# Rebalancing of hit-mask production between the Scalar and Vector engines, and moving the true-logit arithmetic ahead of the last tile

A Trainium2 kernel in raw Bass, reviewed for correctness before it was run.

## The reference

~~~python
import numpy as np
import jax
import jax.numpy as jnp
def _softmax(x, axis=-1):
    return jax.nn.softmax(x, axis=axis)
def _gelu(x):
    return jax.nn.gelu(x, approximate=True)
def _silu(x):
    return jax.nn.silu(x)
def _sigmoid(x):
    return jax.nn.sigmoid(x)
def _layernorm(x, axis=-1, eps=1e-05):
    m = jnp.mean(x, axis=axis, keepdims=True)
    v = jnp.var(x, axis=axis, keepdims=True)
    return (x - m) / jnp.sqrt(v + eps)
def _scatter_add(tgt, idx, src, axis=0):
    return tgt.at[idx].add(src)
def _segment_sum(src, seg, n):
    return jax.ops.segment_sum(src, seg, n)
kernel_name = 'mk_rec_standalone_d1_rec_r8_748985'
def setup_inputs(seed: int=0):
    np.random.seed(seed)
    _w = jnp.asarray
    def _rec_inputs():
        import jax
        import jax.numpy as jnp
        _rk = jax.random.key(seed)
        r_movie_id = jax.random.randint(jax.random.fold_in(_rk, 1), (2048, 1), 145, 999883, jnp.int32)
        r_target_movie_id = jax.random.randint(jax.random.fold_in(_rk, 2), (2048, 1), 238, 999973, jnp.int32)
        return (r_movie_id, r_target_movie_id)
    r_movie_id, r_target_movie_id = _rec_inputs()
    def _L0_rec_setup():
        import jax, jax.numpy as jnp
        import numpy as np
        VOCAB = 125000
        EMBED = 64
        BATCH = 1024
        NUM_SAMPLED = 1024
        NEG_INF = -1000000000.0
        def _log_uniform_expected_count(ids, num_sampled, range_max):
            idsf = ids.astype(jnp.float32)
            p = (jnp.log(idsf + 2.0) - jnp.log(idsf + 1.0)) / jnp.log(float(range_max) + 1.0)
            return -jnp.expm1(num_sampled * jnp.log1p(-p))
        key = jax.random.key(seed)
        k1, k2, k3, k4, k5, k6 = jax.random.split(key, 6)
        movie_id = jax.random.randint(k1, (BATCH, 1), 0, VOCAB, dtype=jnp.int32)
        target_movie_id = jax.random.randint(k2, (BATCH, 1), 0, VOCAB, dtype=jnp.int32)
        sampled_ids = jax.random.randint(k3, (NUM_SAMPLED,), 0, VOCAB, dtype=jnp.int32)
        front_emb = jax.random.normal(k4, (VOCAB, EMBED), dtype=jnp.float32) * 0.05
        after_emb = jax.random.normal(k5, (VOCAB, EMBED), dtype=jnp.float32) * 0.05
        after_bias = jax.random.normal(k6, (VOCAB,), dtype=jnp.float32) * 0.05
        return {'movie_id': movie_id, 'target_movie_id': target_movie_id, 'sampled_ids': sampled_ids, 'front_emb': front_emb, 'after_emb': after_emb, 'after_bias': after_bias}
    _L0_rec_all = _L0_rec_setup()
    _L0_rec_in = {k: v for k, v in _L0_rec_all.items() if k in ('sampled_ids', 'front_emb', 'after_emb', 'after_bias')}
    del _L0_rec_all
    return {'r_movie_id': r_movie_id, 'r_target_movie_id': r_target_movie_id, 'L0_rec_sampled_ids': _L0_rec_in['sampled_ids'], 'L0_rec_front_emb': _L0_rec_in['front_emb'], 'L0_rec_after_emb': _L0_rec_in['after_emb'], 'L0_rec_after_bias': _L0_rec_in['after_bias']}
def reference(r_movie_id, r_target_movie_id, L0_rec_sampled_ids, L0_rec_front_emb, L0_rec_after_emb, L0_rec_after_bias):
    import jax
    import jax.numpy as jnp
    def _L0_rec_ref(movie_id, target_movie_id, sampled_ids, front_emb, after_emb, after_bias):
        import jax, jax.numpy as jnp
        import numpy as np
        VOCAB = 125000
        EMBED = 64
        BATCH = 1024
        NUM_SAMPLED = 1024
        NEG_INF = -1000000000.0
        def _log_uniform_expected_count(ids, num_sampled, range_max):
            idsf = ids.astype(jnp.float32)
            p = (jnp.log(idsf + 2.0) - jnp.log(idsf + 1.0)) / jnp.log(float(range_max) + 1.0)
            return -jnp.expm1(num_sampled * jnp.log1p(-p))
        inputs = front_emb[movie_id[:, 0]]
        labels = target_movie_id[:, 0]
        true_w = after_emb[labels]
        true_b = after_bias[labels]
        samp_w = after_emb[sampled_ids]
        samp_b = after_bias[sampled_ids]
        true_logits = jnp.sum(inputs * true_w, axis=-1) + true_b
        sampled_logits = jnp.einsum('bd,sd->bs', inputs, samp_w) + samp_b
        true_logits = true_logits - jnp.log(_log_uniform_expected_count(labels, NUM_SAMPLED, VOCAB))
        sampled_logits = sampled_logits - jnp.log(_log_uniform_expected_count(sampled_ids, NUM_SAMPLED, VOCAB))[None, :]
        hits = sampled_ids[None, :] == labels[:, None]
        sampled_logits = jnp.where(hits, sampled_logits + NEG_INF, sampled_logits)
        logits = jnp.concatenate([true_logits[:, None], sampled_logits], axis=1)
        loss = jax.nn.logsumexp(logits, axis=1) - logits[:, 0]
        return loss
    y = _L0_rec_ref(r_movie_id, r_target_movie_id, L0_rec_sampled_ids, L0_rec_front_emb, L0_rec_after_emb, L0_rec_after_bias)
    return y
_drawn_inputs = setup_inputs
def setup_inputs(seed=0):
    import zlib
    import numpy as np
    out = dict(_drawn_inputs(seed))
    spreads = {}
    factors = {'L0_rec_front_emb': 8.0, 'L0_rec_after_emb': 8.0, 'L0_rec_after_bias': 7.005}
    for name, (base, spread) in spreads.items():
        noise = np.random.default_rng([zlib.crc32(name.encode()), seed]).standard_normal(out[name].shape)
        drawn = base * np.exp(spread * noise) if base else spread * noise
        out[name] = jnp.asarray(drawn.astype(out[name].dtype))
    for name, factor in factors.items():
        out[name] = (out[name] * factor).astype(out[name].dtype)
    return out
~~~

## The kernel before

This version passed the check below.

~~~python
import math
import numpy as np
import concourse.bass as bass
from concourse import mybir
from concourse.alu_op_type import AluOpType as ALU
from contextlib import ExitStack
P = 128
VOCAB = 125000
EMBED = 64
AUG = EMBED + 1
SAMPLES = 1024
BATCH = 2048
SAMPLE_TILES = SAMPLES // P
TILES = BATCH // P
NEG_INF = -1e9
SLOTS = 3
X_GROUPS = [(0, 1), (1, 2)] + [(t, t + 2) for t in range(2, TILES, 2)]
ACT_MASKS = (0, 2, 4, 6, 8, 10, 11, 13, 15)
QUARTERS = 4
GROUP = 4
BANK = 512
CORR = SAMPLE_TILES + TILES
SQRT_HALF = 0.70710677
LOG_P = (0.070376836, -0.1151461, 0.116769984)
LOG_Q = (-0.12420141, 0.14249323, -0.16668057)
LOG_R = (0.20000714, -0.24999994, 0.3333333)
LN2_LOW, LN2_HIGH = -0.00021219444, 0.6933594
def log_uniform_loss(nc, ids, sample_row, front, after, out):
    f32, i32 = mybir.dt.float32, mybir.dt.int32
    ACT = mybir.ActivationFunctionType
    AX = mybir.AxisListType
    ctx = ExitStack()
    with ctx:
        def sb(name, shape, dt=f32):
            return ctx.enter_context(nc.sbuf_tensor(name, shape, dt))
        def sem(name):
            return ctx.enter_context(nc.semaphore(name))
        LAB = SAMPLE_TILES
        MOV = SAMPLE_TILES + TILES
        COLS = MOV + TILES
        id_cols = sb("id_cols", [P, COLS], i32)
        wrap = sb("wrap", [P, COLS])
        wrapped = sb("wrapped", [P, COLS])
        rows = sb("rows", [P, COLS], i32)
        label = sb("label", [P, TILES])
        neg_label = sb("neg_label", [P, TILES])
        sample_ids = sb("sample_ids", [P, SAMPLES], i32)
        ident = sb("ident", [P, P])
        big = sb("big", [P, 1])
        ln_big = sb("ln_big", [P, 1])
        w_rows = sb("w_rows", [P, SAMPLE_TILES, AUG])
        x_rows = sb("x_rows", [P, TILES, AUG])
        t_rows = sb("t_rows", [P, TILES, AUG])
        f32r = mybir.dt.float32r
        wT_high = sb("wT_high", [P, SAMPLES], f32r)
        wT_low = sb("wT_low", [P, SAMPLES], f32r)
        xT = sb("xT", [P, BATCH // P * P], f32r)
        b_cols = sb("b_cols", [P, SAMPLE_TILES])
        b_split = sb("b_split", [P, SAMPLE_TILES, 2], f32r)
        b_parts = sb("b_parts", [P, SAMPLES], f32r)
        ones = sb("ones", [P, P], f32r)
        masks = sb("masks", [P, TILES, SAMPLES])
        prod = sb("prod", [P, TILES, AUG])
        x12 = sb("x12", [P, 2 * CORR])
        expo = sb("expo", [P, 2 * CORR], i32)
        mant_i = sb("mant_i", [P, 2 * CORR], i32)
        small = sb("small", [P, 2 * CORR])
        expf = sb("expf", [P, 2 * CORR])
        mk = sb("mk", [P, 2 * CORR])
        r = sb("r", [P, 2 * CORR])
        r2 = sb("r2", [P, 2 * CORR])
        r3 = sb("r3", [P, 2 * CORR])
        pa = sb("pa", [P, 2 * CORR])
        pq = sb("pq", [P, 2 * CORR])
        pr = sb("pr", [P, 2 * CORR])
        half = sb("half", [P, 2 * CORR])
        logs = sb("logs", [P, 2 * CORR])
        diff = sb("diff", [P, CORR])
        tt = sb("tt", [P, CORR])
        ser = sb("ser", [P, CORR])
        et = sb("et", [P, CORR])
        quot = sb("quot", [P, CORR])
        sel = sb("sel", [P, CORR], i32)
        neg_id = sb("neg_id", [P, CORR])
        log_count = sb("log_count", [P, CORR])
        row_max = sb("row_max", [P, 2, TILES])
        sums = sb("sums", [P, TILES])
        dots = sb("dots", [P, TILES])
        top = sb("top", [P, TILES])
        shifted = sb("shifted", [P, 2, TILES])
        weights = sb("weights", [P, 2, TILES])
        total = sb("total", [P, TILES])
        log_total = sb("log_total", [P, TILES])
        loss = sb("loss", [P, TILES])
        psum = ctx.enter_context(nc.psum_tensor("psum", [P, 8, BANK], f32))
        def logits(t):
            return psum[:, 2 * (t % SLOTS):2 * (t % SLOTS) + 2, :].rearrange("p a n -> p (a n)")
        def x_bank(g):
            return 2 * SLOTS + g % 2
        def x_arrived(g):
            return sum(16 * (b - a) for a, b in X_GROUPS[g % 2:g + 1:2])
        def x_cols(g):
            a, b = X_GROUPS[g]
            return slice(a * P, b * P)
        ids_in = sem("ids_in")
        row_in = sem("row_in")
        rows_ok = sem("rows_ok")
        consts_ok = sem("consts_ok")
        ident_step = sem("ident_step")
        ident_ok = sem("ident_ok")
        labels_ok = sem("labels_ok")
        w_in = [sem(f"w_in{q}") for q in range(QUARTERS)]
        x_in = [sem(f"x_in{k}") for k in range(2)]
        t_in = [sem(f"t_in{k}") for k in range(GROUP)]
        step = sem("step")
        t_ready = sem("t_ready")
        et_ok = sem("et_ok")
        quot_ok = sem("quot_ok")
        log_count_ok = sem("log_count_ok")
        w_turned = sem("w_turned")
        wT_high_ok = sem("wT_high_ok")
        wT_low_ok = sem("wT_low_ok")
        b_split_ok = sem("b_split_ok")
        b_turned = sem("b_turned")
        b_parts_ok = sem("b_parts_ok")
        x_high_ok = sem("x_high_ok")
        x_turned = sem("x_turned")
        xT_ok = sem("xT_ok")
        logits_ok = sem("logits_ok")
        act_mask = sem("act_mask")
        act_square = sem("act_square")
        dve_mask = sem("dve_mask")
        max_ok = sem("max_ok")
        exp_ok = sem("exp_ok")
        dot_ok = sem("dot_ok")
        shifted_ok = sem("shifted_ok")
        weights_ok = sem("weights_ok")
        total_ok = sem("total_ok")
        log_ok = sem("log_ok")
        loss_ok = sem("loss_ok")
        out_ok = sem("out_ok")
        on_act = lambda t: t in ACT_MASKS
        act_masks = [t for t in range(TILES) if on_act(t)]
        dve_masks = [t for t in range(TILES) if not on_act(t)]
        block = ctx.enter_context(nc.Block())
        @block.sync
        def _(sp):
            sp.dma_start(id_cols[:, :], ids).then_inc(ids_in, 16)
            sp.dma_start(sample_ids[:, :], sample_row.rearrange("(a n) -> a n", a=1).to_broadcast([P, SAMPLES])).then_inc(row_in, 16)
            sp.wait_ge(loss_ok, 1)
            sp.dma_start(out.rearrange("(p t) -> p t", t=TILES), loss[:, :]).then_inc(out_ok, 16)
            sp.wait_ge(out_ok, 16)
        @block.gpsimd
        def _(pool):
            pool.memset(ident[:, :], 0.0).then_inc(ident_step, 1)
            pool.memset(x_rows[:, :, EMBED], 1.0).then_inc(consts_ok, 1)
            pool.memset(ones[:, :].bitcast(f32), 1.0).then_inc(consts_ok, 1)
            pool.memset(b_parts[:, :].bitcast(f32), 0.0).then_inc(consts_ok, 1)
            pool.wait_ge(ident_step, 1)
            pool.affine_select(out=ident[:, :], in_=ident[:, :], compare_op=ALU.not_equal, fill=1.0,
                               base=0, pattern=[[-1, P]], channel_multiplier=1).then_inc(ident_ok, 1)
            def gather(dst, table, col):
                return pool.indirect_dma_start(dst, None, table,
                                               bass.IndirectOffsetOnAxis(ap=rows[:, col:col + 1], axis=0))
            def x_group(g):
                if g >= 2:
                    pool.wait_ge(x_in[g % 2], x_arrived(g - 2))
                for t in range(*X_GROUPS[g]):
                    gather(x_rows[:, t, 0:EMBED], front, MOV + t).then_inc(x_in[g % 2], 16)
            def true_row(t):
                g, k = divmod(t, GROUP)
                if g:
                    pool.wait_ge(t_in[k], 16 * g)
                gather(t_rows[:, t, :], after, LAB + t).then_inc(t_in[k], 16)
            pool.wait_ge(rows_ok, 1)
            for j in range(SAMPLE_TILES):
                gather(w_rows[:, j, :], after, j).then_inc(w_in[j // 2], 16)
            for g in range(len(X_GROUPS)):
                x_group(g)
            for t in range(TILES):
                true_row(t)
        @block.tensor
        def _(pe):
            pe.wait_ge(ident_ok, 1)
            pe.wait_ge(consts_ok, 3)
            def turn_x(g):
                pe.wait_ge(x_in[g % 2], x_arrived(g))
                if g >= 2:
                    pe.wait_ge(xT_ok, g - 1)
                for i, t in enumerate(range(*X_GROUPS[g])):
                    m = nc.tensor.transpose(psum[0:EMBED, x_bank(g), i * P:(i + 1) * P], x_rows[:, t, 0:EMBED],
                                            ident[:, :])
                m.then_inc(x_turned, 1)
            def turn_w(q):
                pe.wait_ge(w_in[q], 32)
                for i in range(2):
                    m = nc.tensor.transpose(psum[0:EMBED, q, i * P:(i + 1) * P], w_rows[:, 2 * q + i, 0:EMBED],
                                            ident[:, :])
                m.then_inc(w_turned, 1)
            def turn_b(h):
                for i in range(4):
                    m = nc.tensor.transpose(psum[0:2, 4 + h, i * P:(i + 1) * P],
                                            b_split[:, 4 * h + i, :].bitcast(f32), ident[:, :])
                m.then_inc(b_turned, 1)
            def warm(n):
                for _ in range(n):
                    nc.tensor.matmul(psum[:, 7, :], ones[:, :], ones[:, 0:1].to_broadcast([P, BANK]), start=True, stop=True)
            for q in range(QUARTERS):
                turn_w(q)
                warm((2, 4, 4, 0)[q])
            pe.wait_ge(b_split_ok, 1)
            turn_b(0)
            turn_b(1)
            warm(1)
            turn_x(0)
            turn_x(1)
            def score(t):
                if t >= SLOTS:
                    pe.wait_ge(exp_ok, t - SLOTS + 1)
                for h in range(2):
                    part = slice(h * BANK, (h + 1) * BANK)
                    o = psum[:, 2 * (t % SLOTS) + h, :]
                    x = xT[:, t * P:(t + 1) * P]
                    nc.tensor.matmul(o, x, wT_high[:, part], start=True, stop=False)
                    nc.tensor.matmul(o, x, wT_low[:, part], start=False, stop=False)
                    m = nc.tensor.matmul(o, ones[:, :], b_parts[:, part], start=False, stop=True)
                m.then_inc(logits_ok, 1)
            pe.wait_ge(wT_low_ok, QUARTERS)
            pe.wait_ge(b_parts_ok, 2)
            for t in range(TILES):
                for g, (a, b) in enumerate(X_GROUPS):
                    if a == t:
                        pe.wait_ge(xT_ok, g + 1)
                score(t)
                if t == 0:
                    turn_x(2)
                elif t % 2 == 0 and t < TILES - 2:
                    turn_x(t // 2 + 2)
        @block.scalar
        def _(act):
            nc.scalar.preload_act_table_set("natural_log_exp_and_others")
            made = [0]
            def square(t):
                nc.scalar.activation(masks[:, t, :], sample_ids[:, :], ACT.Square,
                                     bias=neg_label[:, t:t + 1], scale=1.0).then_inc(act_square, 1)
            def hit(t):
                made[0] += 1
                act.wait_ge(act_square, made[0])
                nc.scalar.activation(masks[:, t, :], masks[:, t, :], ACT.Exp, bias=ln_big[:, 0:1],
                                     scale=-256.0).then_inc(act_mask, 1)
            act.wait_ge(consts_ok, 3)
            act.wait_ge(row_in, 16)
            act.wait_ge(labels_ok, 1)
            def copy_w(q):
                act.wait_ge(w_turned, q + 1)
                c = slice(2 * q * P, (2 * q + 2) * P)
                nc.scalar.copy(wT_high[0:EMBED, c], psum[0:EMBED, q, 0:2 * P])
                nc.scalar.copy(wT_high[EMBED:, c], psum[0:EMBED, q, 0:2 * P]).then_inc(wT_high_ok, 1)
            def copy_b(h):
                act.wait_ge(b_turned, h + 1)
                nc.scalar.copy(b_parts[0:2, h * BANK:(h + 1) * BANK], psum[0:2, 4 + h, :]).then_inc(b_parts_ok, 1)
            def negate_x(g):
                act.wait_ge(x_turned, g + 1)
                n = x_cols(g).stop - x_cols(g).start
                nc.scalar.mul(xT[0:EMBED, x_cols(g)], psum[0:EMBED, x_bank(g), 0:n], -1.0).then_inc(x_high_ok, 1)
            square(0)
            hit(0)
            square(2)
            copy_w(0)
            hit(2)
            act.wait_ge(t_ready, 1)
            nc.scalar.activation(et[:, :], tt[:, :], ACT.Exp, scale=-1.0).then_inc(et_ok, 1)
            copy_w(1)
            square(4)
            copy_w(2)
            act.wait_ge(quot_ok, 1)
            nc.scalar.activation(log_count[:, :], quot[:, :], ACT.Ln).then_inc(log_count_ok, 1)
            hit(4)
            copy_w(3)
            copy_b(0)
            copy_b(1)
            negate_x(0)
            negate_x(1)
            square(6)
            hit(6)
            negate_x(2)
            square(8)
            todo = {1: 10, 2: 11, 4: 13, 5: 15}
            def exps(t):
                act.wait_ge(max_ok, t + 1)
                nc.scalar.activation(logits(t), logits(t), ACT.Exp, bias=row_max[:, 0, t:t + 1], scale=-1.0,
                                     accum_out=sums[:, t:t + 1]).then_inc(exp_ok, 1)
            for u in range(TILES // 2):
                exps(2 * u)
                if u + 2 < TILES // 2:
                    negate_x(u + 3)
                if u in todo:
                    square(todo[u])
                exps(2 * u + 1)
                if u == 0:
                    hit(8)
                if u in todo:
                    hit(todo[u])
            act.wait_ge(shifted_ok, 1)
            nc.scalar.activation(weights[:, :, :], shifted[:, :, :], ACT.Exp).then_inc(weights_ok, 1)
            act.wait_ge(total_ok, 1)
            nc.scalar.activation(log_total[:, :], total[:, :], ACT.Ln).then_inc(log_ok, 1)
        @block.vector
        def _(dve):
            done = [0]
            V = nc.vector
            def make_mask(t):
                V.scalar_tensor_tensor(masks[:, t, :], sample_ids[:, :], label[:, t:t + 1],
                                       big[:, 0:1].to_broadcast([P, SAMPLES]), ALU.is_equal,
                                       ALU.mult).then_inc(dve_mask, 1)
            def link(ins):
                done[0] += 1
                ins.then_inc(step, 1)
                dve.wait_ge(step, done[0])
            def lower_w(q):
                dve.wait_ge(wT_high_ok, q + 1)
                c = slice(2 * q * P, (2 * q + 2) * P)
                for half in (slice(0, EMBED), slice(EMBED, P)):
                    m = V.tensor_tensor(wT_low[half, c], psum[0:EMBED, q, 0:2 * P], wT_high[0:EMBED, c].bitcast(f32),
                                        ALU.subtract)
                m.then_inc(wT_low_ok, 1)
            def lower_x(g):
                dve.wait_ge(x_high_ok, g + 1)
                n = x_cols(g).stop - x_cols(g).start
                V.scalar_tensor_tensor(xT[EMBED:, x_cols(g)], psum[0:EMBED, x_bank(g), 0:n], -1.0,
                                       xT[0:EMBED, x_cols(g)].bitcast(f32), ALU.mult, ALU.subtract).then_inc(xT_ok, 1)
            dve.wait_ge(ids_in, 16)
            link(V.tensor_scalar(wrap[:, :], id_cols[:, :], 0.0, float(VOCAB), ALU.is_lt, ALU.mult))
            link(V.scalar_tensor_tensor(wrapped[:, :], id_cols[:, :], float(VOCAB - 1), wrap[:, :], ALU.min, ALU.add))
            V.tensor_scalar(rows[:, :], wrapped[:, :], 0.0, None, ALU.max).then_inc(rows_ok, 1)
            V.memset(big[:, :], -NEG_INF)
            V.memset(ln_big[:, :], math.log(-NEG_INF))
            V.tensor_scalar(label[:, :], id_cols[:, LAB:MOV], 1.0, None, ALU.mult)
            link(V.tensor_scalar(neg_label[:, :], id_cols[:, LAB:MOV], -1.0, None, ALU.mult))
            V.tensor_scalar(neg_id[:, :], id_cols[:, 0:CORR], 0.0, 3e38, ALU.min, ALU.mult).then_inc(labels_ok, 1)
            V.tensor_scalar(x12[:, 0:CORR], id_cols[:, 0:CORR], 1.0, None, ALU.add)
            link(V.tensor_scalar(x12[:, CORR:], id_cols[:, 0:CORR], 2.0, None, ALU.add))
            bits = x12[:, :].bitcast(i32)
            V.tensor_scalar(expo[:, :], bits, 23, None, ALU.logical_shift_right)
            link(V.tensor_scalar(mant_i[:, :], bits, 0x7fffff, 0x3f000000, ALU.bitwise_and, ALU.bitwise_or))
            m = mant_i[:, :].bitcast(f32)
            V.tensor_scalar(small[:, :], m, SQRT_HALF, None, ALU.is_lt)
            link(V.scalar_tensor_tensor(mk[:, :], m, SQRT_HALF, m, ALU.is_lt, ALU.mult))
            V.scalar_tensor_tensor(expf[:, :], expo[:, :], 126.0, small[:, :], ALU.subtract, ALU.subtract)
            link(V.scalar_tensor_tensor(r[:, :], m, 1.0, mk[:, :], ALU.subtract, ALU.add))
            V.tensor_scalar(pa[:, :], r[:, :], LOG_P[0], LOG_P[1], ALU.mult, ALU.add)
            V.tensor_scalar(pq[:, :], r[:, :], LOG_Q[0], LOG_Q[1], ALU.mult, ALU.add)
            V.tensor_scalar(pr[:, :], r[:, :], LOG_R[0], LOG_R[1], ALU.mult, ALU.add)
            link(V.tensor_tensor(r2[:, :], r[:, :], r[:, :], ALU.mult))
            V.tensor_tensor(pa[:, :], pa[:, :], r[:, :], ALU.mult)
            V.tensor_tensor(pq[:, :], pq[:, :], r[:, :], ALU.mult)
            V.tensor_tensor(pr[:, :], pr[:, :], r[:, :], ALU.mult)
            V.scalar_tensor_tensor(half[:, :], r2[:, :], -0.5, r[:, :], ALU.mult, ALU.add)
            link(V.tensor_tensor(r3[:, :], r2[:, :], r[:, :], ALU.mult))
            link(V.scalar_tensor_tensor(pa[:, :], pa[:, :], LOG_P[2], r3[:, :], ALU.add, ALU.mult))
            link(V.scalar_tensor_tensor(pa[:, :], pq[:, :], LOG_Q[2], pa[:, :], ALU.add, ALU.add))
            link(V.tensor_tensor(pa[:, :], pa[:, :], r3[:, :], ALU.mult))
            link(V.scalar_tensor_tensor(pa[:, :], pr[:, :], LOG_R[2], pa[:, :], ALU.add, ALU.add))
            link(V.tensor_tensor(pa[:, :], pa[:, :], r3[:, :], ALU.mult))
            link(V.scalar_tensor_tensor(pa[:, :], expf[:, :], LN2_LOW, pa[:, :], ALU.mult, ALU.add))
            link(V.tensor_tensor(half[:, :], half[:, :], pa[:, :], ALU.add))
            link(V.scalar_tensor_tensor(logs[:, :], expf[:, :], LN2_HIGH, half[:, :], ALU.mult, ALU.add))
            link(V.tensor_tensor(diff[:, :], logs[:, CORR:], logs[:, 0:CORR], ALU.subtract))
            log_range = math.log(VOCAB + 1.0)
            c = [SAMPLES / (n * log_range ** n) for n in range(1, 6)]
            link(V.tensor_scalar(tt[:, :], diff[:, :], c[4], c[3], ALU.mult, ALU.add))
            link(V.tensor_tensor(tt[:, :], tt[:, :], diff[:, :], ALU.mult))
            for n in (2, 1, 0):
                link(V.scalar_tensor_tensor(tt[:, :], tt[:, :], c[n], diff[:, :], ALU.add, ALU.mult))
            e = [(-1.0) ** n / math.factorial(n + 1) for n in range(7)]
            V.tensor_scalar(sel[:, :], tt[:, :], 0.5, None, ALU.is_lt).then_inc(t_ready, 1)
            link(V.tensor_scalar(ser[:, :], tt[:, :], e[6], e[5], ALU.mult, ALU.add))
            link(V.tensor_tensor(ser[:, :], ser[:, :], tt[:, :], ALU.mult))
            for n in (4, 3, 2, 1, 0):
                link(V.scalar_tensor_tensor(ser[:, :], ser[:, :], e[n], tt[:, :], ALU.add, ALU.mult))
            dve.wait_ge(et_ok, 1)
            link(V.tensor_scalar(quot[:, :], et[:, :], -1.0, 1.0, ALU.mult, ALU.add))
            link(V.copy_predicated(quot[:, :], sel[:, :], ser[:, :]))
            V.tensor_tensor(quot[:, :], quot[:, :], neg_id[:, :], ALU.add).then_inc(quot_ok, 1)
            def split_b():
                for q in range(QUARTERS):
                    dve.wait_ge(w_in[q], 32)
                dve.wait_ge(log_count_ok, 1)
                link(V.tensor_tensor(b_cols[:, :], log_count[:, 0:SAMPLE_TILES], w_rows[:, :, EMBED], ALU.subtract))
                link(V.tensor_copy(b_split[:, :, 0], b_cols[:, :]))
                V.tensor_tensor(b_split[:, :, 1], b_cols[:, :], b_split[:, :, 0].bitcast(f32), ALU.subtract).then_inc(b_split_ok, 1)
            lower_w(0)
            lower_w(1)
            split_b()
            lower_w(2)
            lower_w(3)
            dve.wait_ge(row_in, 16)
            lower_x(0)
            lower_x(1)
            make_mask(dve_masks[0])
            def top_logit(t):
                dve.wait_ge(logits_ok, t + 1)
                if on_act(t):
                    dve.wait_ge(act_mask, act_masks.index(t) + 1)
                else:
                    dve.wait_ge(dve_mask, dve_masks.index(t) + 1)
                V.tensor_tensor_reduce(out=logits(t), in0=logits(t), in1=masks[:, t, :],
                                       scale=1.0, scalar=3e38, op0=ALU.add, op1=ALU.min,
                                       accum_out=row_max[:, 0, t:t + 1]).then_inc(max_ok, 1)
            def dot(t):
                g, k = divmod(t, GROUP)
                dve.wait_ge(x_in[(t // 2 + 1) % 2], x_arrived(t // 2 + 1))
                dve.wait_ge(t_in[k], 16 * (g + 1))
                V.tensor_tensor_reduce(out=prod[:, t, :], in0=x_rows[:, t, :], in1=t_rows[:, t, :],
                                       scale=1.0, scalar=0.0, op0=ALU.mult, op1=ALU.add,
                                       accum_out=dots[:, t:t + 1]).then_inc(dot_ok, 1)
            dots_at = {8: 1, 9: 2, 10: 2, 11: 2, 12: 2, 13: 2, 14: 2, 15: 3}
            dots_done = 0
            dve.wait_ge(consts_ok, 3)
            for t in range(TILES):
                top_logit(t)
                if t % 2 and t // 2 + 2 < TILES // 2:
                    lower_x(t // 2 + 3)
                if t == 0:
                    lower_x(2)
                if t % 2 == 0 and t // 2 + 1 < len(dve_masks):
                    make_mask(dve_masks[t // 2 + 1])
                for _ in range(dots_at.get(t, 0)):
                    dot(dots_done)
                    dots_done += 1
            dve.wait_ge(dot_ok, TILES)
            link(V.tensor_tensor(row_max[:, 1, :], log_count[:, SAMPLE_TILES:], dots[:, :], ALU.subtract))
            link(V.tensor_tensor(top[:, :], row_max[:, 0, :], row_max[:, 1, :], ALU.min))
            V.tensor_tensor(shifted[:, 0, :], top[:, :], row_max[:, 0, :], ALU.subtract)
            V.tensor_tensor(shifted[:, 1, :], top[:, :], row_max[:, 1, :], ALU.subtract).then_inc(shifted_ok, 1)
            dve.wait_ge(weights_ok, 1)
            dve.wait_ge(exp_ok, TILES)
            link(V.tensor_tensor(total[:, :], sums[:, :], weights[:, 0, :], ALU.mult))
            V.tensor_tensor(total[:, :], total[:, :], weights[:, 1, :], ALU.add).then_inc(total_ok, 1)
            dve.wait_ge(log_ok, 1)
            V.tensor_tensor(loss[:, :], log_total[:, :], shifted[:, 1, :], ALU.subtract).then_inc(loss_ok, 1)
def kernel(**inputs):
    import concourse.bacc as bacc
    from concourse.bass_utils import run_bass_kernel_spmd as run
    nc = bacc.Bacc("TRN2", target_bir_lowering=False, num_devices=1)
    got = {k: np.asarray(v) for k, v in inputs.items()}
    sampled = got["L0_rec_sampled_ids"]
    arrays = {
        "ids": np.concatenate([sampled.reshape(SAMPLE_TILES, P).T, got["r_target_movie_id"].reshape(P, TILES),
                               got["r_movie_id"].reshape(P, TILES)], axis=1),
        "sample_row": sampled,
        "front": got["L0_rec_front_emb"],
        "after": np.concatenate([got["L0_rec_after_emb"], got["L0_rec_after_bias"].reshape(VOCAB, 1)], axis=1),
    }
    arrays = {k: np.ascontiguousarray(a) for k, a in arrays.items()}
    args = [nc.dram_tensor(k, a.shape, mybir.dt.from_np(a.dtype), kind="ExternalInput").ap()
            for k, a in arrays.items()]
    out = nc.dram_tensor("out", (BATCH,), mybir.dt.float32, kind="ExternalOutput").ap()
    log_uniform_loss(nc, *args, out)
    return run(nc, [arrays], core_ids=[0]).results[0]["out"]
~~~

## The change

The change evens out the hit masks: the Scalar engine is assigned the even tiles and the Vector engine the odd ones, eight each. The Vector engine builds its masks one step further ahead, two of them before the tile loop, so that a mask is always ready when its logits arrive. The remaining true-row dots and the true-logit column are computed before the last tile's reduction. That shortens the serial tail between the last `top_logit` and the final loss.

~~~diff
--- before.py
+++ after.py
@@ -14,9 +14,9 @@
 TILES = BATCH // P
 NEG_INF = -1e9
 SLOTS = 3
 X_GROUPS = [(0, 1), (1, 2)] + [(t, t + 2) for t in range(2, TILES, 2)]
-ACT_MASKS = (0, 2, 4, 6, 8, 10, 11, 13, 15)
+ACT_MASKS = (0, 2, 4, 6, 8, 10, 12, 14)
 QUARTERS = 4
 GROUP = 4
 BANK = 512
 CORR = SAMPLE_TILES + TILES
@@ -394,11 +394,12 @@
             split_b()
             lower_w(2)
             lower_w(3)
             dve.wait_ge(row_in, 16)
+            make_mask(dve_masks[0])
             lower_x(0)
             lower_x(1)
-            make_mask(dve_masks[0])
+            make_mask(dve_masks[1])
             def top_logit(t):
                 dve.wait_ge(logits_ok, t + 1)
                 if on_act(t):
                     dve.wait_ge(act_mask, act_masks.index(t) + 1)
@@ -413,24 +414,29 @@
                 dve.wait_ge(t_in[k], 16 * (g + 1))
                 V.tensor_tensor_reduce(out=prod[:, t, :], in0=x_rows[:, t, :], in1=t_rows[:, t, :],
                                        scale=1.0, scalar=0.0, op0=ALU.mult, op1=ALU.add,
                                        accum_out=dots[:, t:t + 1]).then_inc(dot_ok, 1)
-            dots_at = {8: 1, 9: 2, 10: 2, 11: 2, 12: 2, 13: 2, 14: 2, 15: 3}
+            dots_at = {8: 1, 9: 2, 10: 2, 11: 2, 12: 2, 13: 2, 14: 1}
             dots_done = 0
             dve.wait_ge(consts_ok, 3)
             for t in range(TILES):
+                if t == TILES - 1:
+                    while dots_done < TILES:
+                        dot(dots_done)
+                        dots_done += 1
+                    dve.wait_ge(dot_ok, TILES)
+                    link(V.tensor_tensor(row_max[:, 1, :], log_count[:, SAMPLE_TILES:], dots[:, :], ALU.subtract))
                 top_logit(t)
                 if t % 2 and t // 2 + 2 < TILES // 2:
                     lower_x(t // 2 + 3)
                 if t == 0:
                     lower_x(2)
-                if t % 2 == 0 and t // 2 + 1 < len(dve_masks):
-                    make_mask(dve_masks[t // 2 + 1])
+                if t % 2 == 0 and t // 2 + 2 < len(dve_masks):
+                    make_mask(dve_masks[t // 2 + 2])
                 for _ in range(dots_at.get(t, 0)):
                     dot(dots_done)
                     dots_done += 1
-            dve.wait_ge(dot_ok, TILES)
-            link(V.tensor_tensor(row_max[:, 1, :], log_count[:, SAMPLE_TILES:], dots[:, :], ALU.subtract))
+            dve.wait_ge(max_ok, TILES)
             link(V.tensor_tensor(top[:, :], row_max[:, 0, :], row_max[:, 1, :], ALU.min))
             V.tensor_tensor(shifted[:, 0, :], top[:, :], row_max[:, 0, :], ALU.subtract)
             V.tensor_tensor(shifted[:, 1, :], top[:, :], row_max[:, 1, :], ALU.subtract).then_inc(shifted_ok, 1)
             dve.wait_ge(weights_ok, 1)
~~~

## The check

The check is the build for the chip, then a run in the instruction-level simulator with its race detector on. The run must end, and the outputs must be finite and agree with the reference within bounds. The ways it can end:

A. it passes
B. a data race: two accesses to the same memory (SBUF, PSUM or DRAM) that nothing orders, a PSUM bank conflict among them
C. a semaphore race: a wait that different increments can meet, or an increment or clear that is not ordered with a wait and can change what the wait sees
D. deadlock or hang: instructions wait on each other for ever, whether the build finds the cycle, the simulator stops, or the run times out
E. NaN or inf turns up in an output or on the way
F. wrong values: finite, but they differ from the reference by more than the check allows
G. a read of memory that was never written or still holds another tile's data, or an access out of bounds
H. the build refuses the kernel: no space, an operand or instruction that the hardware rules do not allow, or a check of the builder such as low-precision accumulation
I. the chip stops the program with an error

## The review, before the run

**Mask ownership (least trusted).** `ACT_MASKS` is now (0, 2, 4, 6, 8, 10, 12, 14), so `dve_masks` is [1, 3, 5, 7, 9, 11, 13, 15]. `ACT_MASKS` drives only the Vector engine's lists and the waits in `top_logit`.

The Scalar program names its tiles by hand. It makes 0, 2, 4, 6 and 8 explicitly, then follows `todo = {1: 10, 2: 11, 4: 13, 5: 15}`, which the diff leaves alone. Scalar therefore still writes masks 0, 2, 4, 6, 8, 10, 11, 13, 15.
- Tiles 11, 13 and 15 have two writers.
- Tiles 12 and 14 have none.

**Tile 11, worked out.** The Vector engine issues `make_mask(dve_masks[t // 2 + 2])` at t=6, which is `make_mask(11)`, right after `top_logit(6)`. Scalar at u=2 issues `exps(4)`, `negate_x(5)`, `square(11)`, `exps(5)`, `hit(11)`.

What the Vector engine has waited on from Scalar by then:
- `act_mask` >= 4, which is `hit(6)`.
- `x_high_ok` >= 6 in `lower_x(5)`, which is `negate_x(5)`, the instruction just before `square(11)`.
- `logits_ok` >= 7, which through `score(6)` implies `exp_ok` >= 4, so `exps(3)`.

None of these covers `square(11)` or `hit(11)`.

In the other direction, `exps(5)` waits for `max_ok` >= 6. That is `top_logit(5)`, which precedes `make_mask(11)` on the Vector queue. So the Scalar write, read and rewrite of `masks[:, 11, :]` is unordered with the Vector write of the same bytes. With roughly a microsecond per 1024-column instruction, `hit(11)` and `make_mask(11)` also fall at about the same time.

If `make_mask(11)` lands between `square` and `hit`, `hit` sees 0 at every miss and turns it into 1e9.

Tiles 13 and 15 repeat the pattern: `make_mask(13)` follows `top_logit(8)` while `square(13)` follows `exps(8)`, and `make_mask(15)` follows `top_logit(10)` while `square(15)` follows `exps(10)`.

**Tiles 12 and 14.** `top_logit(12)` waits `act_mask` >= 7, which `hit(11)` satisfies. `top_logit(14)` waits for 8, which `hit(13)` satisfies. Neither blocks, and both then read mask columns that no instruction wrote; the simulator holds NaN there. This is a second fault, but it comes six tiles after the first conflict over tile 11.

**Semaphore counts.** `act_mask` gets nine increments and its largest wait is 8. `dve_mask` gets eight: two before the loop, then t = 0, 2, 4, 6, 8, 10. `act_square` matches `made`. Each has one incrementing engine, with every increment on a compute instruction of it, so there is no ambiguous wait.

**Early masks.** `make_mask(1)` and `make_mask(3)` follow `dve.wait_ge(row_in, 16)`. `label` and `big` are long finished by then. Safe.

**Dots.** The schedule gives 1 + 5·2 + 1 = 12 by t=14, and the `while` issues the last four. The arrival waits in `dot` are unchanged, and `dve.wait_ge(dot_ok, TILES)` covers the read of `dots`. None of these waits depends on `top_logit(15)`, so the move makes no cycle.

**`row_max`.** The early write goes to plane 1, while Scalar's bias reads use plane 0, so the bytes are disjoint. `log_count` was already awaited in `split_b`. The new `dve.wait_ge(max_ok, TILES)` orders the last accumulator before `top`. Safe.

**PSUM.** Slot reuse through `exp_ok`, and the `x_bank` handshake through `xT_ok`, are unchanged. `lower_x` keeps its place relative to `top_logit`. Safe.

**Build.** No new operand form, dtype or allocation appears.

**Chances:** A 2%, B 79%, C 1%, D 1%, E 6%, F 2%, G 8%, H 1%, I 0%.

Forecast: B.

## The result

The version failed with a data race.

~~~text
RaceCondition: Single-core race (core 0)
WRITE(masks) without proper synchronization with prior op WRITE(masks) which is Activation instruction #36, but this WRITE is only synchronized with Activation instructions through #35.
Prior Instruction I-461 : ACT Activation out=[dt.float32@masks_set+11264:[[16384, 128], [1, 1024]]] in=[dt.int32@sample_ids_set:[[1024, 128], [1, 1024]], dt.float32@neg_label_set+11:[[16, 128], [1, 1]], 1, 0] func=ActivationFunctionType.Square  update:S[act_square]++1
Current Instruction I-650 : DVE TensorScalarPtr out=[dt.float32@masks_set+11264:[[16384, 128], [1, 1024]]] in=[dt.int32@sample_ids_set:[[1024, 128], [1, 1024]], dt.float32@label_set+11:[[16, 128], [1, 1]], dt.float32@big_set:[[1, 128], [0, 1024]]] op0=AluOpType.is_equal reverse0=False op1=AluOpType.mult reverse1=False apply_transpose=False is_tensor_scalar_addr=False is_scalar_tensor_tensor=True is_tensor_tensor_scan=False negate_second_output=False  update:S[dve_mask]++1
~~~

## The repair

A later version passed the same check. Against the failing version:

~~~diff
--- before.py
+++ after.py
@@ -285,7 +285,7 @@
             hit(6)
             negate_x(2)
             square(8)
-            todo = {1: 10, 2: 11, 4: 13, 5: 15}
+            todo = {1: 10, 2: 12, 4: 14}
             def exps(t):
                 act.wait_ge(max_ok, t + 1)
                 nc.scalar.activation(logits(t), logits(t), ACT.Exp, bias=row_max[:, 0, t:t + 1], scale=-1.0,
~~~

## Why

**The fault.** Ownership of the hit masks is written down twice. `ACT_MASKS` feeds `on_act`, `act_masks` and `dve_masks`, and so fixes which tiles the Vector engine builds and which semaphore `top_logit` waits on. The Scalar program ignores that tuple. It names tiles 0, 2, 4, 6 and 8 directly and takes the rest from `todo = {1: 10, 2: 11, 4: 13, 5: 15}`.

The change made the tuple `(0, 2, 4, 6, 8, 10, 12, 14)` and left `todo` alone. `dve_masks` became 1, 3, 5, 7, 9, 11, 13, 15. Tiles 11, 13 and 15 then had two writers, and 12 and 14 had none.

**The message.** The offset 11264 is 11 × 1024, and both operands read column 11 (`neg_label_set+11`, `label_set+11`). The two instructions are therefore `square(11)` on Scalar and `make_mask(11)` on Vector.

Counting activations from 1, with the table preload left out:
- There are 24 up to `square(8)`.
- Trip u=0 gives `exps(0)` 25, `negate_x(3)` 26, `exps(1)` 27, `hit(8)` 28.
- Trip u=1 gives `exps(2)` 29, `negate_x(4)` 30, `square(10)` 31, `exps(3)` 32, `hit(10)` 33.
- Trip u=2 gives `exps(4)` 34, `negate_x(5)` 35, `square(11)` 36.

On the Vector engine, t=5 runs `lower_x(5)`, whose `dve.wait_ge(x_high_ok, g + 1)` waits for 6, that is `negate_x(5)`. At t=6 comes `make_mask(dve_masks[t // 2 + 2])` with index 5, which is tile 11. The furthest Scalar instruction it has waited for is #35, and the rival write is #36. That is exactly what the tool reports.

The reverse order is missing too. Scalar's last wait on the Vector engine before `square(11)` is `max_ok` >= 5 in `exps(4)`. Before `hit(11)` it is `max_ok` >= 6 in `exps(5)`. Both point to reductions ahead of `make_mask(11)`.

**The repair.** The one changed line, `todo = {1: 10, 2: 12, 4: 14}`, makes Scalar build 0, 2, 4, 6, 8, 10, 12 and 14. Every mask then has one writer, and no mask is left unwritten.

The seventh increment of `act_mask` now comes from `hit(12)` and the eighth from `hit(14)`, so the counts that `top_logit(12)` and `top_logit(14)` wait for mean the right tiles. Both hits come in time: of the reductions, `hit(12)` waits for nothing past `max_ok` >= 6 and `hit(14)` for nothing past `max_ok` >= 10. This cures the fault, because the second writer is gone rather than ordered or hidden.

**Not involved.** The repair leaves the earlier `make_mask` calls, the new `dots_at`, the early `row_max[:, 1, :]` and `dve.wait_ge(max_ok, TILES)` as they were, and that version passed.

**Not settled.** The run stopped at tile 11. The same race on tiles 13 and 15, and the unwritten masks of tiles 12 and 14, follow from the code but were not reported. The message also does not show where `hit(11)` would have fallen in time.

## On a chip

It could do harm on a chip. By the code, masks 12 and 14 are never written, so `top_logit` would add whatever SBUF held there, and a `make_mask` landing between `square` and `hit` would turn every miss into 1e9. The Trainium skill's architecture overview says engines run in parallel unless a semaphore orders them, so that interleaving is possible; no chip run is shown.

## The review in hindsight

The review was right, on the letter and on the pair of instructions. The deciding step was to ask who reads the changed constant: "`ACT_MASKS` drives only the Vector engine's lists and the waits in `top_logit`." It then compared that with the hand-written `todo`.

It also listed the latest waits on Scalar that the Vector engine had behind it at `make_mask(11)`, among them the one for `negate_x(5)`, "the instruction just before `square(11)`". The tool's #35 and #36 say the same. It put the unwritten masks second because the tile 11 conflict comes earlier in the loop, which fits the first report.

One sentence rests on nothing shown: that `hit(11)` and `make_mask(11)` "also fall at about the same time". The skill pages give costs per instruction, but no timing of this kernel was available. The argument did not need it, since the missing order in both directions is enough.

## What to carry to other kernels

When a change reassigns work between engines through a table, list for each engine the items its own program really emits, and compare the lists: each reassigned item must stand on exactly one engine's list and none may be left out. Look for a second, hand-written copy of the same assignment. A counting semaphore does not reveal the mismatch, because a wait for the seventh increment is met by whichever item comes seventh.
